# A change to a kernel

A Trainium2 kernel in raw Bass. Each change is traced through the code before it is run; then its result is given, and at the end why.

## The inputs

From the reference program:

~~~python
kernel_name = 'mk_seq_preln_d1_jaxref_r4_5c7816'
_drawn_inputs = setup_inputs
def setup_inputs(seed: int=0):
    np.random.seed(seed)
    _w = jnp.asarray
    def _L0_attn_setup():
        import jax, jax.numpy as jnp
        import numpy as np
        B, S, H = (2, 512, 512)
        NH, HD = (16, H // 16)
        WINDOW = 256
        THETA = 10000.0
        EPS = 1e-06
        def rmsnorm(x, w):
            var = jnp.mean(jnp.square(x), axis=-1, keepdims=True)
            return x * jax.lax.rsqrt(var + EPS) * w
        def rope(x, cos, sin):
            d2 = x.shape[-1] // 2
            x1, x2 = (x[..., :d2], x[..., d2:])
            c = cos[None, :, None, :]
            s = sin[None, :, None, :]
            return jnp.concatenate([x1 * c - x2 * s, x2 * c + x1 * s], axis=-1)
        key = jax.random.key(seed)
        k1, k2, k3 = jax.random.split(key, 3)
        sc = 1.0 / np.sqrt(H)
        return {'hidden_states': jax.random.normal(k1, (B, S, H), dtype=jnp.float32), 'Wqkv': jax.random.normal(k2, (H, 3 * H), dtype=jnp.float32) * sc, 'q_norm_w': jnp.ones((H,), dtype=jnp.float32), 'k_norm_w': jnp.ones((H,), dtype=jnp.float32), 'Wo': jax.random.normal(k3, (H, H), dtype=jnp.float32) * sc}
    _L0_attn_in = _L0_attn_setup()
    def _L0_ffn_setup():
        import jax, jax.numpy as jnp
        import numpy as np
        def ternary_quantize(t, threshold, scale):
            return jnp.where(t > threshold, scale, jnp.where(t < -threshold, -scale, 0.0)).astype(t.dtype)
        key = jax.random.key(seed)
        k1, k2, k3 = jax.random.split(key, 3)
        B, S, D = (4, 1024, 512)
        x = jax.random.normal(k1, (B, S, D), dtype=jnp.float32)
        weight = jax.random.normal(k2, (D, D), dtype=jnp.float32) * 0.02
        rram_variation = jax.random.normal(k3, (D, D), dtype=jnp.float32) * 0.05
        return {'x': x, 'weight': weight, 'rram_variation': rram_variation}
    _L0_ffn_in = _L0_ffn_setup()
    _d = {'L0_attn_hidden_states': _L0_attn_in['hidden_states'], 'L0_attn_Wqkv': _L0_attn_in['Wqkv'], 'L0_attn_q_norm_w': _L0_attn_in['q_norm_w'], 'L0_attn_k_norm_w': _L0_attn_in['k_norm_w'], 'L0_attn_Wo': _L0_attn_in['Wo'], 'L0_ffn_weight': _L0_ffn_in['weight'], 'L0_ffn_rram_variation': _L0_ffn_in['rram_variation']}
    _x0 = _d['L0_attn_hidden_states']
    _d['L0_attn_hidden_states'] = jax.random.normal(jax.random.fold_in(jax.random.key(seed), 1), (1, 2048, 512), dtype=_x0.dtype)
    del _x0
    return _d
def setup_inputs(seed=0):
    import zlib
    import numpy as np
    out = dict(_drawn_inputs(seed))
    spreads = {'L0_attn_q_norm_w': (1.0, 0.2), 'L0_attn_k_norm_w': (1.0, 0.2)}
    factors = {}
    for name, (base, spread) in spreads.items():
        noise = np.random.default_rng([zlib.crc32(name.encode()), seed]).standard_normal(out[name].shape)
        drawn = base * np.exp(spread * noise) if base else spread * noise
        out[name] = jnp.asarray(drawn.astype(out[name].dtype))
    for name, factor in factors.items():
        out[name] = (out[name] * factor).astype(out[name].dtype)
    return out
~~~

## The kernel

This version passes the check below. Parts that the changes do not touch are left out, as marked.

~~~python
from contextlib import ExitStack
import numpy as np
import concourse.bass as bass
from concourse import mybir
F32 = mybir.dt.float32
F32R = mybir.dt.float32r
BF16 = mybir.dt.bfloat16
U32 = mybir.dt.uint32
ALU = mybir.AluOpType
ACT = mybir.ActivationFunctionType
AX_X = mybir.AxisListType.X
P = 128
SEQ, DIM = 2048, 512
HEADS, HEAD_DIM = 16, 32
HALF = HEAD_DIM // 2
WINDOW = 256
TILES = SEQ // P
CHUNKS = DIM // P
GROUP = 512
GT = GROUP // P
GROUPS = SEQ // GROUP
PAIRS = TILES // 2
STEPS = HEADS * PAIRS
STACKED = 3 * HEAD_DIM
MAXROWS = 2
NSTACK = 3
ST_LAG = 10
PV_LAG = 11
# ... lines 29 to 36 left out
    def done(self, instruction):
        return instruction.then_inc(self.sem, 1)
    def wait(self, engine, i):
        if i >= 0:
            engine.wait_ge(self.sem, i + 1)
class Arrivals:
    def __init__(self, sem, parts=1):
        self.sem, self.parts = sem, parts
    def sent(self, instruction):
        return instruction.then_inc(self.sem, 16)
    def wait(self, engine, use):
        if use >= 0:
            engine.wait_ge(self.sem, 16 * self.parts * (use + 1))
def build(nc, x_d, wqkv_d, qkw_d, wo_d, wf_d, rram_d, cos_d, sin_d, ident_d, out_d):
    ctx = ExitStack()
    with ctx:
        def sb(name, shape, dt=F32):
            return ctx.enter_context(nc.sbuf_tensor(name, shape, dt))
        def steps(name):
            return Steps(ctx.enter_context(nc.semaphore(name)))
        def arrivals(name, parts=1):
            return Arrivals(ctx.enter_context(nc.semaphore(name)), parts)
        sum_scr = nc.dram_tensor("sum_scr", [2, HEADS, SEQ // 2], F32, kind="Internal").ap()
        rec_scr = nc.dram_tensor("rec_scr", [2, HEADS, SEQ // 2], F32, kind="Internal").ap()
        qk_scr = nc.dram_tensor("qk_scr", [2, HEADS, 3, HEAD_DIM, SEQ], F32, kind="Internal").ap()
# ... lines 62 to 64 left out
        wqk = region_w[:, 0:8192].rearrange("p (s k n) -> p s k n", s=2, k=CHUNKS)
# ... lines 66 to 72 left out
        region_t = sb("region_t", [P, 8192], F32R)
        x_t = [region_t[:, 4096 * i:4096 * (i + 1)].rearrange("p (s k t) -> p s k t", s=2, k=CHUNKS)
               for i in range(2)]
        wo = region_t[:, 0:4096].rearrange("p (s k n) -> p s k n", s=2, k=CHUNKS)
        wf = region_t[:, 4096:8192].rearrange("p (s k n) -> p s k n", s=2, k=CHUNKS)
        region_o = sb("region_o", [P, 8192])
        qk_raw = region_o[:, 0:4096].rearrange("p (k n) -> p k n", k=CHUNKS)
        v_raw = region_o[:, 4096:6144].rearrange("p (k n) -> p k n", k=CHUNKS)
        rope = region_o[:, 0:2048].rearrange("p (i t) -> p i t", i=4)
        unit = region_o[:, 2048:6144].rearrange("p (i t) -> p i t", i=8)
        square = region_o[:, 6144:7168].rearrange("p (i t) -> p i t", i=2)
        sqsum = region_o[:, 7168:8192].rearrange("p (i t) -> p i t", i=2)
        o_t = region_o[:, :].rearrange("p (c t) -> p c t", c=CHUNKS)
        v = sb("v", [P, TILES, DIM])
        region_m = sb("region_m", [P, 5120])
        x_in = region_m[:, 0:2048].rearrange("p (i n) -> p i n", i=GT)
# ... lines 89 to 91 left out
        o_stage = region_m[:, 3072:4096].rearrange("p (i t) -> p i t", i=2)
        x3 = region_m[:, 0:2048].rearrange("p (i n) -> p i n", i=4)
        x1 = region_m[:, 2048:4096].rearrange("p (i n) -> p i n", i=4)
        y3 = region_m[:, 4096:5120].rearrange("p (i n) -> p i n", i=2)
        normed = sb("normed", [P, 4, GROUP])
        out_stage = normed
        half_h = sb("half_h", [P, 4, GROUP], F32R)
        last_h = region_t[:, 0:2048].rearrange("p (i t) -> p i t", i=4)
        stage_w = sb("stage_w", [P, 2, 1024])
        rec_bc = sb("rec_bc", [P, SEQ])
        last_n = rec_bc[:, :].rearrange("p (i t) -> p i t", i=4)
        diag = sb("diag", [P, 2, GROUP])
        ident = sb("ident", [P, P])
        ident_bf = sb("ident_bf", [P, P], BF16)
        ones = sb("ones", [P, P])
        mask = sb("mask", [P, 2, P])
        qkw = sb("qkw", [P, 8])
        ln_bias = sb("ln_bias", [P, 2])
        stats = sb("stats", [P, GT, 6])
        mean_var = sb("mean_var", [P, GT, 2])
        dev = sb("dev", [P, GT])
        rstd = sb("rstd", [P, GT])
        rms_dev = sb("rms_dev", [P, 2, GT])
        rms_rec = sb("rms_rec", [P, 2, GT])
# ... lines 116 to 121 left out
        below = stage_w[:, 0, 0:DIM].bitcast(BF16).rearrange("p (i n) -> p i n", i=2)
        xq = stage_w[:, 1, 0:DIM].bitcast(BF16).rearrange("p (i n) -> p i n", i=2)
        psum = ctx.enter_context(nc.psum_tensor("psum", [P, 8, 512], F32))
        BANK_XT, BANK_SUMS, BANK_PAIR, BANK_RMS = 0, 1, 2, 6
        BANK_ST, BANK_O = 4, 6
# ... lines 127 to 134 stand in the diff
        a_half = [arrivals(f"a_half{i}", 3) for i in range(4)]
        w_high, w_low = steps("w_high"), steps("w_low")
        bn, aggr, ln_dev, ln_rstd, xhat = (steps(n) for n in ("bn", "aggr", "ln_dev", "ln_rstd", "xhat"))
        xtr, xt_high, xt_low = steps("xtr"), steps("xt_high"), steps("xt_low")
        qk_mm, v_mm, v_out = steps("qk_mm"), steps("v_mm"), steps("v_out")
        roped, squared, rotated, sq_added = steps("roped"), steps("squared"), steps("rotated"), steps("sq_added")
        sq_mm, r_dev, r_rec, diag_s, rms_mm = (steps(n) for n in ("sq_mm", "r_dev", "r_rec", "diag_s", "rms_mm"))
        scaled, q_high, q_low, k_low = steps("scaled"), steps("q_high"), steps("q_low"), steps("k_low")
        a_stack = [[arrivals(f"a_stack{i}{half}", 3) for half in range(2)] for i in range(NSTACK)]
        a_ones = [arrivals(f"a_ones{i}") for i in range(NSTACK)]
        a_rows = [arrivals(f"a_rows{i}") for i in range(2)]
        a_stage = [arrivals(f"a_stage{i}", 3) for i in range(2)]
        a_sums, a_recs, a_bc = arrivals("a_sums"), arrivals("a_recs"), arrivals("a_bc", 4)
        a_wraw = [arrivals(f"a_wraw{i}") for i in range(2)]
        a_wraw2 = [arrivals(f"a_wraw2{i}", 2) for i in range(2)]
# ... lines 150 to 155 left out
        a_x3 = [arrivals(f"a_x3{i}") for i in range(4)]
        a_out = [arrivals(f"a_out{i}") for i in range(4)]
        o_high, o_low, wo_mm, x1_s = steps("o_high"), steps("o_low"), steps("wo_mm"), steps("x1_s")
# ... lines 159 to 165 left out
        def pair_free(engine, n):
# ... lines 167 to 169 left out
            if p < 4:
                roped.wait(engine, 4 * (4 * g + p) + 3)
# ... lines 172 to 182 stand in the diff
            return normed[:, n % 4, :].bitcast(F32R) if n < 8 * GROUPS - 4 else last_n[:, n % 4, :].bitcast(F32R)
        def buffer_free(engine, n):
            if n < 8 * GROUPS - 4:
                a_half[n % 4].wait(engine, n // 4 - 1)
        def low_wait(engine, n):
            if n in LOW_DVE:
                k_low.wait(engine, LOW_DVE.index(n))
# ... lines 190 to 195 left out
        LOW_DVE = [8 * GROUPS - 4, 8 * GROUPS - 3]
# ... lines 197 to 199 left out
        STAGED = {4 * c + 4 + PV_LAG: c for c in range(2 * HEADS)}
        after = {2 * c + half: 32 * c + 28 + PV_LAG + 6 * half for c in range(CHUNKS) for half in range(2)}
        LOAD_SUMS = {n + 2: u for u, n in after.items()}
        RECIP = {n + 5 + 2 * (u % 2): u for u, n in after.items()}
# ... lines 204 to 209 stand in the diff
        @block.sync
        def _(eng):
            def load_x(g):
                for i in range(GT):
                    a_x.sent(eng.dma_start(x_in[:, i, :], x_tiles[GT * g + i]))
            def load_wo(k):
                if k >= 2:
                    wo_low.wait(eng, k - 2)
                a_wraw[k % 2].sent(eng.dma_start(stage_w[:, k % 2, 0:DIM], wo_d[P * k:P * (k + 1), :]))
            def load_trig(g):
                cols = slice(GROUP * g, GROUP * (g + 1))
                a_trig[g % 2].sent(eng.dma_start(trig[:, g % 2, 0, :], cos_d[:, cols]))
                a_trig[g % 2].sent(eng.dma_start(trig[:, g % 2, 1, :], sin_d[:, cols]))
            def store_half(g, c):
                n = 8 * g + c
                qk, hg, half = c // 4, (c // 2) % 2, c % 2
                for s in range(3):
# ... lines 227 to 229 left out
                        low_wait(eng, n)
                    dst = qk_scr[qk, 8 * hg:8 * hg + 8, s, HALF * half:HALF * (half + 1),
# ... lines 232 to 244 stand in the diff
            a_zero.sent(eng.dma_start(ones_scr[MAXROWS:rest, :], rec_bc[0:rest - MAXROWS, :]))
            const_set.wait(eng, 3)
            a_zero.sent(eng.dma_start(ones_scr[0:MAXROWS, :].rearrange("r (b t) -> (r b) t", t=P),
                                      ones[0:MAXROWS * SEQ // P, :]))
            xhat.wait(eng, GT - 1)
            load_x(1)
            for k in range(2):
                load_wo(k)
            for g in range(GROUPS):
                if g + 1 < GROUPS:
                    roped.wait(eng, 16 * (g - 1) + 15)
                    load_trig(g + 1)
                if g:
                    for c in range(4, 8):
                        store_half(g - 1, c)
                if g + 2 < GROUPS:
                    xhat.wait(eng, GT * (g + 1) + 3)
                    load_x(g + 2)
                if g + 1 < GROUPS:
                    for c in range(4):
                        store_half(g, c)
            def load_stack(h, half):
                i = h % NSTACK
                cols = slice(half_from(h), SEQ) if half else slice(0, half_from(h))
# ... lines 269 to 271 left out
                else:
                    rows = P
                    a_zero.wait(eng, 0)
                    if i < 2:
                        qk_mm.wait(eng, 8 * GROUPS - 1)
                    else:
                        v_mm.wait(eng, TILES - 1)
                    if half == 0:
                        a_ones[i].sent(eng.dma_start(f32(k_stack[i][STACKED:P, :]), ones_scr))
                a_stack[i][half].sent(eng.dma_start(f32(q_stack[i][STACKED:rows, cols]),
# ... lines 282 to 285 left out
            for i in range(2):
                a_half[i].wait(eng, 2 * (GROUPS - 1) - 1)
# ... lines 288 to 290 left out
            for i in range(2):
                a_half[i].wait(eng, 2 * GROUPS - 1)
            load_stack(0, 1)
            load_stack(1, 0)
            def load_x3(t):
                if t >= 4:
                    x1_s.wait(eng, t - 4)
                a_x3[t % 4].sent(eng.dma_start(x3[:, t % 4, :], x_tiles[t]))
            for s in range(LAST):
                if s in M_TR:
# ... lines 301 to 303 left out
                    dst = q_stack[h % NSTACK][STACKED:STACKED + MAXROWS, 1024 * half:1024 * (half + 1)]
                    a_rows[c % 2].sent(eng.dma_start(f32(dst), f32(max_rows[:, c % 2, :])))
                if s == 6:
                    load_stack(1, 1)
                if s in (8, 12):
                    load_stack(2, (8, 12).index(s))
                if s in (7, 9, 11, 13):
                    store_half(GROUPS - 1, {7: 6, 9: 7, 11: 2, 13: 3}[s])
                if s == 20:
                    for i in range(2, 4):
                        a_half[i].wait(eng, 2 * GROUPS - 1)
# ... lines 315 to 318 left out
                if s in STAGED:
                    c = STAGED[s]
                    h, half = divmod(c, 2)
# ... lines 322 to 334 stand in the diff
                    a_recs.wait(eng, u)
                    o_done.wait(eng, 2 * (u - 2) + 1)
                    for h in range(4):
                        a_bc.sent(eng.dma_start(
                            rec_bc[HEAD_DIM * h:HEAD_DIM * (h + 1), 1024 * half:1024 * (half + 1)],
                            rec_scr[half, 4 * c + h:4 * c + h + 1, :].to_broadcast([HEAD_DIM, SEQ // 2])))
                if s in LOAD_SUMS:
                    u = LOAD_SUMS[s]
                    c, half = divmod(u, 2)
                    a_stage[half].wait(eng, 4 * c + 3)
                    recd.wait(eng, u - 2)
                    a_sums.sent(eng.dma_start(sums[:, u % 2, :], sum_scr[half, 4 * c:4 * c + 4, :].rearrange(
                        "h (i t) -> (h i) t", t=32)))
                if s in RECIP:
                    u = RECIP[s]
                    c, half = divmod(u, 2)
# ... lines 351 to 361 stand in the diff
                if s + 8 in TERN:
                    k = TERN.index(s + 8)
# ... lines 364 to 367 left out
                    a_wraw2[k % 2].sent(eng.dma_start(stage_w[:, k % 2, 0:DIM], wf_d[P * k:P * (k + 1), :]))
                    a_wraw2[k % 2].sent(eng.dma_start(stage_w[:, k % 2, DIM:2 * DIM], rram_d[P * k:P * (k + 1), :]))
            for t in range(TILES):
                if t + 4 < TILES:
                    load_x3(t + 4)
                if t >= 3:
                    out_s.wait(eng, t - 3)
                    a_out[(t - 3) % 4].sent(eng.dma_start(out_tiles[t - 3], out_stage[:, (t - 3) % 4, :]))
            for t in range(TILES - 3, TILES):
                out_s.wait(eng, t)
                a_out[t % 4].sent(eng.dma_start(out_tiles[t], out_stage[:, t % 4, :]))
            for i in range(4):
                a_out[i].wait(eng, TILES // 4 - 1)
        @block.tensor
        def _(eng):
# ... lines 383 to 411 stand in the diff
                if g == 0:
                    wv_high.wait(eng, CHUNKS - 1)
                    wv_low.wait(eng, CHUNKS - 1)
                j = 0
                for k in range(CHUNKS):
                    for a, b in SPLIT:
                        last = nc.tensor.matmul(psum[:, BANK_PAIR + 2 * (n % 2) + e, :],
                                                x_t[g % 2][:, b, k, P * i:P * (i + 1)],
                                                wv[:, a, k, :], start=(j == 0), stop=(j == 11))
                        j += 1
                v_mm.done(last)
            def sum_squares(g, s):
                sq_added.wait(eng, 6 * g + 3 * s + 2)
                r_dev.wait(eng, 2 * g + s - 1)
                for i in range(GT):
                    last = nc.tensor.matmul(psum[:, BANK_SUMS, i:i + 1], sqsum[:, s, P * i:P * (i + 1)],
                                            ones[:, 0:1], start=True, stop=True)
                sq_mm.done(last)
            def spread_rms(g, s):
                diag_s.wait(eng, GT * (2 * g + s) + GT - 1)
                if g:
                    scaled.wait(eng, 8 * (g - 1) + 4 * s + 3)
                rms_mm.done(nc.tensor.matmul(psum[:, BANK_RMS + s, :], ones[:, :], diag[:, s, :],
                                             start=True, stop=True))
            a_const.wait(eng, 0)
# ... lines 437 to 439 left out
            for g in range(GROUPS):
                xt_high.wait(eng, GT * g + 3)
                xt_low.wait(eng, GT * g + 3)
# ... lines 443 to 456 left out
            def scores(n):
# ... lines 458 to 465 left out
                elif n == 0:
                    r_dev.wait(eng, 2 * GROUPS - 1)
                    xt_low.wait(eng, TILES - 1)
# ... lines 469 to 471 left out
                for e in range(2):
                    qt = 2 * j + e
                    k0 = max(0, qt - 2)
                    last = nc.tensor.matmul(psum[:, 2 * (n % 2) + e, P * (k0 - qt + 2):3 * P],
# ... lines 476 to 486 left out
            def scores_t(n):
# ... lines 488 to 493 left out
                for e in range(2):
# ... lines 495 to 497 left out
                    last = nc.tensor.matmul(psum[:, BANK_ST + e, 0:P * (q1 - kt)],
# ... lines 499 to 501 left out
            def times_v(n):
# ... lines 503 to 505 left out
                if n % 4 == 0:
                    staged.wait(eng, c - 2)
                    if n == 0:
                        scaled.wait(eng, 8 * GROUPS - 1)
                cols = slice(P * (n % 4), P * (n % 4 + 1))
                for b in range(3):
                    for e in range(2):
# ... lines 513 to 517 left out
                        for r, w in ((2 * e, v[:, kt, HEAD_DIM * h:HEAD_DIM * (h + 1)]),
                                     (2 * e + 1, ones[:, 0:HEAD_DIM])):
                            last = nc.tensor.matmul(psum[32 * r:32 * r + 32, BANK_O + c % 2, cols], w, probs,
# ... lines 521 to 523 left out
            for s in range(STEPS + PV_LAG):
                if 0 <= s - ST_LAG < STEPS:
                    scores_t(s - ST_LAG)
                if s < STEPS:
                    scores(s)
                else:
                    if s - 2 < STEPS:
# ... lines 531 to 533 left out
                if s in W_TR:
                    k, d0 = transpose_w(W_TR[s])
                    for e in range(2):
                        last = nc.tensor.transpose(psum[:, 2 * (s % 2) + e, 3 * P:4 * P],
                                                   w_fold[:, k % 2, P * (d0 + e):P * (d0 + e + 1)], ident[:, :])
                    w_tr.done(last)
                if 0 <= s - PV_LAG < STEPS:
                    times_v(s - PV_LAG)
            def project_o(t, chunks):
                g, i = divmod(t, GT)
                if chunks[0] == 0:
                    if t >= 4:
                        x1_s.wait(eng, t - 4)
                    elif t == 0:
                        wo_high.wait(eng, CHUNKS - 1)
# ... lines 549 to 556 stand in the diff
                                                start=(c == 0 and a + b == 0), stop=(c == CHUNKS - 1 and a == 1))
                if chunks[-1] == CHUNKS - 1:
                    wo_mm.done(last)
            def transpose_xq(t):
# ... lines 561 to 564 left out
                for c in range(CHUNKS):
                    last = nc.tensor.transpose(psum[:, BANK_XQ + t % 2, 0:DIM // 2].bitcast(BF16)[:, P * c:P * (c + 1)],
                                               xq[:, t % 2, P * c:P * (c + 1)], ident_bf[:, :])
                xq_tr.done(last)
            def ffn(t):
# ... lines 570 to 574 left out
                else:
                    expd.wait(eng, 2 * STEPS - 1)
                j = 0
                for c in range(CHUNKS):
                    for a in range(2):
                        last = nc.tensor.matmul(psum[:, BANK_FFN + t % 2, :], xq_t[t % 2][:, c, :], wf[:, a, c, :],
                                                start=(j == 0), stop=(j == 7))
                        j += 1
                ffn_mm.done(last)
            m_row.wait(eng, 2 * HEADS - 1)
            for t in range(GT):
                project_o(t, range(CHUNKS - 1))
            for t in range(TILES + 3):
                if t < TILES:
                    project_o(t, range(CHUNKS - 1 if t < GT else 0, CHUNKS))
# ... lines 590 to 594 left out
        def _(eng):
            const_set.wait(eng, 3)
            def ln_sqrt(g):
                aggr.wait(eng, GT * g + 3)
                ln_rstd.wait(eng, g - 1)
                ln_dev.done(nc.scalar.activation(dev[:, :], mean_var[:, :, 1], ACT.Sqrt, bias=ln_bias[:, 0:1]))
            def high_x(t):
                xtr.wait(eng, t)
                g, i = divmod(t, GT)
# ... lines 604 to 610 stand in the diff
                    qk_mm.wait(eng, 8 * g + c)
                    m = 4 * g + p - 1
                    if m >= 0:
                        sq_added.wait(eng, 3 * (m // 2) + (0 if m % 2 == 0 else 2))
                    squared.done(nc.scalar.activation(square[:, half, :],
                                                      psum[:, BANK_PAIR + 2 * ((6 * g + p) % 2) + half, :],
                                                      ACT.Square))
            def rms_sqrt(g, s):
# ... lines 619 to 622 left out
                r_dev.done(nc.scalar.activation(rms_dev[:, s, :], psum[:, BANK_SUMS, 0:GT], ACT.Sqrt,
                                                bias=ln_bias[:, 1:2], scale=1.0 / DIM))
            def evacuate_v(g, p, e):
                t = GT * g + 2 * p + e
                v_mm.wait(eng, t)
                v_out.done(nc.scalar.copy(v[:, t, :], psum[:, BANK_PAIR + 2 * ((6 * g + 4 + p) % 2) + e, :]))
            def high_qk(g, c):
                n = 8 * g + c
                scaled.wait(eng, n)
# ... lines 632 to 642 stand in the diff
                for p in range(4):
                    squares(g, p)
                    if p == 2:
                        rms_sqrt(g, 0)
                    if g + 1 < GROUPS:
                        high_x(GT * (g + 1) + p)
# ... lines 649 to 657 stand in the diff
                    high_qk(g, 2 * e)
                    high_qk(g, 2 * e + 1)
                rms_sqrt(g, 1)
                for e in range(2):
                    evacuate_v(g, 1, e)
                    if g + 1 == GROUPS:
                        high_qk(g, 4 + 2 * e)
                        high_qk(g, 5 + 2 * e)
            def exponentials(n):
                h, j = head_pair(n)
                pv.wait(eng, n - 3)
                if n == 0:
                    xtr.wait(eng, TILES - 1)
                    roped.wait(eng, 16 * GROUPS - 1)
                for e in range(2):
                    st.wait(eng, 2 * n + e)
                    cols = P * min(3, TILES - 2 * j - e)
                    expd.done(nc.scalar.activation(prob[:, n % NPT, e, 0:cols], psum[:, BANK_ST + e, 0:cols],
                                                   ACT.Exp, scale=SCALE))
            def stage(c):
                pv.wait(eng, 4 * c + 3)
                if c >= 2:
                    a_stage[c % 2].wait(eng, c // 2 - 1)
                staged.done(nc.scalar.copy(o_stage[:, c % 2, :], psum[:, BANK_O + c % 2, :]))
            def high_o(g, chunks):
                for c in chunks:
                    o_done.wait(eng, GROUPS * c + g)
                    if g < 2 and c == 0:
                        st.wait(eng, TILES * (HEADS - 2 + g) - 1)
                    if g >= 2:
                        wo_mm.wait(eng, GT * (g - 2) + 3)
                    o_high.done(nc.scalar.copy(o_split[g % 2][:, 0, c, :], o_t[:, c, GROUP * g:GROUP * (g + 1)]))
            for s in range(STEPS + PV_LAG + 2):
                if 0 <= s - ST_LAG < STEPS:
# ... lines 692 to 694 left out
                if s in EARLY_O:
                    high_o(0, [EARLY_O.index(s)])
                if s in WO_S:
                    k = WO_S.index(s)
                    if k == 0:
                        for i in range(4):
# ... lines 701 to 710 stand in the diff
                    dev3.done(nc.scalar.activation(dev[:, t % 4:t % 4 + 1], mean_var[:, t % 4, 1:2], ACT.Sqrt,
                                                   bias=ln_bias[:, 0:1]))
                if 0 <= t - 2 < TILES:
# ... lines 714 to 716 left out
                    xq_out.done(nc.scalar.copy(
                        xq_t[u % 2][:, :, :],
                        psum[:, BANK_XQ + u % 2, 0:DIM // 2].bitcast(BF16).rearrange("p (c t) -> p c t", c=CHUNKS)))
        @block.gpsimd
        def _(eng):
# ... lines 722 to 758 left out
            for g in range(GROUPS):
# ... lines 760 to 765 left out
                for c in range(4):
                    low_qk(g, c)
# ... lines 768 to 774 stand in the diff
                if n + ST_LAG - 2 in EARLY_O:
                    low_o(0, EARLY_O.index(n + ST_LAG - 2))
# ... lines 777 to 781 left out
                if j < PAIRS - 1:
                    far = prob[:, n % NPT, :, 2 * P:3 * P]
# ... lines 784 to 793 stand in the diff
            def ln_stats(g):
                for i in range(GT):
                    a_x.wait(eng, g)
                    xhat.wait(eng, GT * (g - 1) + i)
                    bn.done(vec.bn_stats(stats[:, i, :], x_in[:, i, :]))
                for i in range(GT):
                    bn.wait(eng, GT * g + i)
                    aggr.done(vec.bn_aggr(mean_var[:, i, :], stats[:, i, :]))
            def ln_recip(g):
                ln_dev.wait(eng, g)
                ln_rstd.done(vec.reciprocal(rstd[:, :], dev[:, :]))
            def normalise(t):
                g, i = divmod(t, GT)
                ln_rstd.wait(eng, g)
                xtr.wait(eng, t - 2)
                xhat.done(vec.tensor_scalar(x_hat[:, t % 2, :], x_in[:, i, :], mean_var[:, i, 0:1],
                                            rstd[:, i:i + 1], ALU.subtract, ALU.mult))
            def low_x(t):
# ... lines 812 to 824 stand in the diff
                    roped.done(vec.scalar_tensor_tensor(rope[:, i, :], psum[:, banks + half, :],
                                                        qkw[:, 2 * p + half:2 * p + half + 1],
                                                        trig[:, g % 2, s, :], ALU.mult, ALU.mult))
            def rms_recip(g, s):
                m = 2 * g + s
                r_dev.wait(eng, m)
                r_rec.done(vec.reciprocal(rms_rec[:, s, :], rms_dev[:, s, :]))
# ... lines 832 to 834 left out
                for i in range(GT):
                    diag_s.done(vec.tensor_scalar(diag[:, s, P * i:P * (i + 1)], ident[:, :],
                                                  rms_rec[:, s, i:i + 1], None, ALU.mult))
            def scale_qk(g, c):
# ... lines 839 to 842 left out
                scaled.done(vec.tensor_tensor(f32(low_buffer(n)), unit[:, c, :], psum[:, BANK_RMS + s, :],
                                              ALU.mult))
            def low_w(k):
# ... lines 846 to 862 stand in the diff
                if more:
                    ln_stats(g + 1)
                    ln_recip(g + 1)
                    normalise(t)
                    normalise(t + 1)
                for p in range(4):
                    rope_products(g, p)
                    if more:
                        low_x(t + p)
                        if p < 2:
                            normalise(t + 2 + p)
# ... lines 874 to 880 stand in the diff
                                                          ALU.subtract))
                    if p == 2:
# ... lines 883 to 886 left out
            def fill(h):
                if h == 0:
                    r_dev.wait(eng, 2 * GROUPS - 1)
                else:
                    maxed.wait(eng, PAIRS * h - 2)
                filled.done(vec.memset(psum[:, 0:2, 0:P], LOWEST))
            def merge(n):
# ... lines 894 to 898 left out
                merged.done(vec.copy_predicated(psum[:, 2 * (n % 2):2 * (n % 2) + 2, 0:P], mask[:, :, :].bitcast(U32),
                                                psum[:, 2 * (n % 2):2 * (n % 2) + 2, 2 * P:3 * P]))
# ... lines 901 to 913 left out
            def split_maxima(c):
# ... lines 915 to 918 left out
                cols = neg_max[:, h % 2, PAIRS * half:PAIRS * (half + 1)]
# ... lines 920 to 940 left out
            def split_wf(i, s):
                k, d0 = i // 2, 2 * (i % 2)
                w_tr.wait(eng, i)
                for e in range(2):
                    src = psum[:, 2 * (s % 2) + e, 3 * P:4 * P]
# ... lines 946 to 954 left out
            def divide(i):
                c, g = divmod(i, GROUPS)
                cols = slice(GROUP * g, GROUP * (g + 1))
# ... lines 958 to 1064 left out
~~~

## The check

Each version is built for the chip and then run in the instruction-level simulator with its race detector on. The run must end, and the outputs must be finite and agree with the reference within bounds. A version can fail by a data race, a semaphore race, a deadlock, NaN or inf, wrong values, a read of memory that it has not written, or a refusal by the build. The simulator fills memory that was never written with NaN and refuses most reads of bytes that still belong to an earlier tile.

## Change 1, to the kernel above

~~~diff
--- before.py
+++ after.py
@@ -127,8 +127,9 @@
         BANK_WO, BANK_XQ, BANK_FFN = 0, 6, 4
         zero_set, a_zero = steps("zero_set"), arrivals("a_zero", 3)
         const_set, mask_set, ident_cast = steps("const_set"), steps("mask_set"), steps("ident_cast")
-        a_const = arrivals("a_const", 2)
-        a_w = [[arrivals(f"a_w{part}{k}") for k in range(CHUNKS)] for part in range(2)]
+        a_const, a_qkw = arrivals("a_const"), arrivals("a_qkw")
+        a_wqk = [arrivals(f"a_wqk{p}") for p in range(4)]
+        a_wv = arrivals("a_wv")
         wv_high, wv_low = steps("wv_high"), steps("wv_low")
         a_x = arrivals("a_x", GT)
         a_trig = [arrivals(f"a_trig{i}", 2) for i in range(2)]
@@ -172,11 +173,14 @@
                 squared.wait(engine, 8 * g + 2 * p + 1)
             else:
                 v_out.wait(engine, 4 * g + 2 * (p - 4) + 1)
-        def w_halves(k):
+        def w_halves(p):
             for half in range(2):
-                yield (qk_raw[:, k, :].rearrange("c (g h x f) -> c x g h f", g=4, x=2, f=HALF)[:, half],
-                       lambda s, half=half: wqk[:, s, k, :].rearrange(
-                           "c (g x h f) -> c x g h f", g=4, x=2, f=HALF)[:, half])
+                yield (qk_raw[:, :, 256 * p:256 * (p + 1)].rearrange(
+                           "c k (h x f) -> c x k h f", x=2, f=HALF)[:, half],
+                       lambda s, half=half: wqk[:, s, :, 256 * p + P * half:256 * p + P * (half + 1)].rearrange(
+                           "c k (h f) -> c k h f", f=HALF))
+        def xt_bank(t):
+            return (BANK_XT, BANK_RMS, BANK_RMS + 1, BANK_SUMS)[t] if t < GT else BANK_XT
         def high_buffer(n):
             return half_h[:, n % 4, :] if n < 8 * GROUPS - 4 else last_h[:, n % 4, :]
         def low_buffer(n):
@@ -204,6 +208,8 @@
         SPREAD = {n + 7 + 2 * (u % 2): u for u, n in after.items()}
         DIVIDE = {n + 11 + 2 * (u % 2) + q: 2 * u + q for u, n in after.items() for q in range(2)}
         EARLY_O = [STEPS - 3, STEPS + 1, STEPS + 5]
+        SPLIT_O = [(0, 0), (0, 1), (0, 2), (1, 0), (1, 1), (1, 2), (0, 3), (1, 3)] + [
+            (g, c) for g in (2, 3) for c in range(CHUNKS)]
         LAST = STEPS + 32
         WO_S = [16, 20, 24, 28]
         block = ctx.enter_context(nc.Block())
@@ -232,13 +238,14 @@
                                  GROUP * g:GROUP * (g + 1)]
                     a_half[n % 4].sent(eng.dma_start(dst, f32(high_buffer(n) if high else low_buffer(n))))
             load_x(0)
-            for dst, src in ((ident, ident_d), (qkw, qkw_d)):
-                a_const.sent(eng.dma_start(dst[:, :], src))
-            for k in range(CHUNKS):
-                a_w[0][k].sent(eng.dma_start(qk_raw[:, k, :], wqkv_d[P * k:P * (k + 1), 0:2 * DIM]))
+            a_const.sent(eng.dma_start(ident[:, :], ident_d))
+            w_rows = wqkv_d.rearrange("(k p) n -> p k n", p=P)
+            for p in range(4):
+                cols = slice(256 * p, 256 * (p + 1))
+                a_wqk[p].sent(eng.dma_start(qk_raw[:, :, cols], w_rows[:, :, cols]))
+            a_qkw.sent(eng.dma_start(qkw[:, :], qkw_d))
             load_trig(0)
-            for k in range(CHUNKS):
-                a_w[1][k].sent(eng.dma_start(v_raw[:, k, :], wqkv_d[P * k:P * (k + 1), 2 * DIM:3 * DIM]))
+            a_wv.sent(eng.dma_start(v_raw, w_rows[:, :, 2 * DIM:3 * DIM]))
             zero_set.wait(eng, 0)
             rest = P - STACKED
             a_zero.sent(eng.dma_start(zero_scr, rec_bc[0:rest, :]))
@@ -322,13 +329,13 @@
                     staged.wait(eng, c)
                     tokens = slice(1024 * half, 1024 * (half + 1))
                     rows = HEAD_DIM * (h % 4)
+                    dst = sum_scr[half, h, :].rearrange("(j e t) -> e j t", e=2, t=P)
+                    src = o_stage[HEAD_DIM:HEAD_DIM + 65:64, c % 2, :].rearrange("p (j t) -> p j t", t=P)
+                    a_stage[c % 2].sent(eng.dma_start(dst, src))
                     for e in range(2):
                         dst = o_t[rows:rows + HEAD_DIM, h // 4, tokens].rearrange("p (j e t) -> p e j t", e=2, t=P)
                         src = o_stage[64 * e:64 * e + HEAD_DIM, c % 2, :].rearrange("p (j t) -> p j t", t=P)
                         a_stage[c % 2].sent(eng.dma_start(dst[:, e], src))
-                    dst = sum_scr[half, h, :].rearrange("(j e t) -> e j t", e=2, t=P)
-                    src = o_stage[HEAD_DIM:HEAD_DIM + 65:64, c % 2, :].rearrange("p (j t) -> p j t", t=P)
-                    a_stage[c % 2].sent(eng.dma_start(dst, src))
                 if s in SPREAD:
                     u = SPREAD[s]
                     c, half = divmod(u, 2)
@@ -351,11 +358,11 @@
                     recd.wait(eng, u)
                     a_recs.sent(eng.dma_start(rec_scr[half, 4 * c:4 * c + 4, :].rearrange("h (i t) -> (h i) t", t=32),
                                               recs[:, u % 2, :]))
-                if s == STEPS + PV_LAG + 1:
+                if s in (STEPS + PV_LAG + 1, STEPS + PV_LAG + 3):
                     expd.wait(eng, 2 * STEPS - 1)
                     selected.wait(eng, 2 * STEPS - HEADS - 1)
                     pv.wait(eng, STEPS - 1)
-                    for t in range(4):
+                    for t in ((0, 1) if s == STEPS + PV_LAG + 1 else (2, 3)):
                         load_x3(t)
                 if s + 6 in WO_S[2:]:
                     load_wo(WO_S.index(s + 6))
@@ -383,29 +390,27 @@
             SPLIT = ((0, 0), (0, 1), (1, 0))
             def transpose_x(t):
                 xhat.wait(eng, t)
-                xt_high.wait(eng, t - 1)
-                xt_low.wait(eng, t - 1)
+                if t >= GT:
+                    xt_high.wait(eng, t - 1)
+                    xt_low.wait(eng, t - 1)
                 for k in range(CHUNKS):
-                    last = nc.tensor.transpose(psum[:, BANK_XT, P * k:P * (k + 1)],
+                    last = nc.tensor.transpose(psum[:, xt_bank(t), P * k:P * (k + 1)],
                                                x_hat[:, t % 2, P * k:P * (k + 1)], ident[:, :])
                 xtr.done(last)
             def project_qk(g, p):
                 n = 6 * g + p
                 pair_free(eng, n)
-                order = [(half, k) for half in range(2) for k in range(CHUNKS)]
-                if n == 0:
-                    order = [(half, k) for k in range(CHUNKS) for half in range(2)]
-                for half, k in order:
-                    if n == 0 and half == 0:
-                        w_high.wait(eng, 2 * k + 1)
-                        w_low.wait(eng, 2 * k + 1)
-                    for a, b in SPLIT:
-                        w = wqk[:, a, k, 256 * p + P * half:256 * p + P * (half + 1)]
-                        last = nc.tensor.matmul(psum[:, BANK_PAIR + 2 * (n % 2) + half, :], w,
-                                                x_t[g % 2][:, b, k, :], start=(k == 0 and a + b == 0),
-                                                stop=(k == CHUNKS - 1 and a == 1))
-                    if k == CHUNKS - 1:
-                        qk_mm.done(last)
+                for half in range(2):
+                    if g == 0:
+                        w_high.wait(eng, 2 * p + half)
+                        w_low.wait(eng, 2 * p + half)
+                    for k in range(CHUNKS):
+                        for a, b in SPLIT:
+                            w = wqk[:, a, k, 256 * p + P * half:256 * p + P * (half + 1)]
+                            last = nc.tensor.matmul(psum[:, BANK_PAIR + 2 * (n % 2) + half, :], w,
+                                                    x_t[g % 2][:, b, k, :], start=(k == 0 and a + b == 0),
+                                                    stop=(k == CHUNKS - 1 and a == 1))
+                    qk_mm.done(last)
             def project_v(g, p, e):
                 n, i = 6 * g + 4 + p, 2 * p + e
                 pair_free(eng, n)
@@ -549,8 +554,8 @@
                         wo_low.wait(eng, CHUNKS - 1)
                         maxed.wait(eng, STEPS - 1)
                 for c in chunks:
-                    o_high.wait(eng, CHUNKS * g + c)
-                    o_low.wait(eng, CHUNKS * g + c)
+                    o_high.wait(eng, SPLIT_O.index((g, c)))
+                    o_low.wait(eng, SPLIT_O.index((g, c)))
                     for a, b in SPLIT:
                         last = nc.tensor.matmul(psum[:, BANK_WO + t % 4, :],
                                                 o_split[g % 2][:, a, c, P * i:P * (i + 1)], wo[:, b, c, :],
@@ -604,7 +609,7 @@
                 if g >= 2:
                     v_mm.wait(eng, GT * (g - 2) + 3)
                 xt_high.done(nc.scalar.copy(x_t[g % 2][:, 0, :, P * i:P * (i + 1)],
-                                            psum[:, BANK_XT, :].rearrange("p (k t) -> p k t", k=CHUNKS)))
+                                            psum[:, xt_bank(t), :].rearrange("p (k t) -> p k t", k=CHUNKS)))
             def squares(g, p):
                 for half in range(2):
                     c = 2 * p + half
@@ -632,11 +637,14 @@
                 buffer_free(eng, n)
                 q_high.done(nc.scalar.copy(high_buffer(n), f32(low_buffer(n))))
             ln_sqrt(0)
-            for k in range(CHUNKS):
-                high_x(k)
-                a_w[0][k].wait(eng, 0)
-                for raw, kept in w_halves(k):
+            def high_w(p):
+                a_wqk[p].wait(eng, 0)
+                for raw, kept in w_halves(p):
                     w_high.done(nc.scalar.copy(kept(0), raw))
+            high_w(0)
+            for t in range(GT):
+                high_x(t)
+            high_w(1)
             for g in range(GROUPS):
                 if g + 1 < GROUPS:
                     ln_sqrt(g + 1)
@@ -649,9 +657,11 @@
                     if p < 2 and g:
                         high_qk(g - 1, 4 + 2 * p)
                         high_qk(g - 1, 5 + 2 * p)
-                    if p == 1 and g == 0:
+                    if p < 2 and g == 0:
+                        high_w(2 + p)
+                    if p == 2 and g == 0:
+                        a_wv.wait(eng, 0)
                         for k in range(CHUNKS):
-                            a_w[1][k].wait(eng, 0)
                             wv_high.done(nc.scalar.copy(wv[:, 0, k, :], v_raw[:, k, :]))
                 for e in range(2):
                     evacuate_v(g, 0, e)
@@ -701,10 +711,12 @@
                             a_half[i].wait(eng, 2 * GROUPS - 1)
                     a_wraw[k % 2].wait(eng, k // 2)
                     wo_high.done(nc.scalar.copy(wo[:, 0, k, :], stage_w[:, k % 2, 0:DIM]))
+            high_o(1, range(CHUNKS - 1))
             high_o(0, [CHUNKS - 1])
+            high_o(1, [CHUNKS - 1])
             for t in range(TILES + 2):
                 if t < TILES:
-                    if t % GT == 1 and t // GT + 1 < GROUPS:
+                    if t % GT == 1 and 1 < t // GT + 1 < GROUPS:
                         high_o(t // GT + 1, range(CHUNKS))
                     aggr3.wait(eng, t)
                     rstd3.wait(eng, t - 4)
@@ -768,7 +780,7 @@
             for c in range(4, 8):
                 low_qk(GROUPS - 1, c)
             def low_o(g, c):
-                o_high.wait(eng, CHUNKS * g + c)
+                o_high.wait(eng, SPLIT_O.index((g, c)))
                 o_low.done(nc.gpsimd.tensor_tensor(o_split[g % 2][:, 1, c, :], o_t[:, c, GROUP * g:GROUP * (g + 1)],
                                                    f32(o_split[g % 2][:, 0, c, :]), ALU.subtract))
             for n in range(STEPS):
@@ -784,10 +796,8 @@
                     selected.done(nc.gpsimd.affine_select(out=far, in_=far, compare_op=ALU.is_ge, fill=0.0,
                                                           base=WINDOW - 1 - 2 * P, pattern=[[0, 2], [-1, P]],
                                                           channel_multiplier=1))
-            low_o(0, CHUNKS - 1)
-            for g in range(1, GROUPS):
-                for c in range(CHUNKS):
-                    low_o(g, c)
+            for g, c in SPLIT_O[CHUNKS - 1:]:
+                low_o(g, c)
         @block.vector
         def _(eng):
             vec = nc.vector
@@ -812,13 +822,14 @@
                 g, i = divmod(t, GT)
                 xt_high.wait(eng, t)
                 xt_low.done(vec.tensor_tensor(x_t[g % 2][:, 1, :, P * i:P * (i + 1)],
-                                              psum[:, BANK_XT, :].rearrange("p (k t) -> p k t", k=CHUNKS),
+                                              psum[:, xt_bank(t), :].rearrange("p (k t) -> p k t", k=CHUNKS),
                                               f32(x_t[g % 2][:, 0, :, P * i:P * (i + 1)]), ALU.subtract))
             def rope_products(g, p):
                 m = 4 * g + p
                 banks = BANK_PAIR + 2 * ((6 * g + p) % 2)
                 squared.wait(eng, 8 * g + 2 * p + 1)
                 a_trig[g % 2].wait(eng, g // 2)
+                a_qkw.wait(eng, 0)
                 for i, (half, s) in enumerate(((0, 0), (1, 1), (1, 0), (0, 1))):
                     if m:
                         rotated.wait(eng, 2 * (m - 1) + i // 2)
@@ -846,17 +857,18 @@
                 for i, (raw, kept) in enumerate(w_halves(k)):
                     w_high.wait(eng, 2 * k + i)
                     w_low.done(vec.tensor_tensor(kept(1), raw, f32(kept(0)), ALU.subtract))
-            a_const.wait(eng, 0)
-            ident_cast.done(vec.tensor_copy(ident_bf[:, :], ident[:, :]))
             ln_stats(0)
             ln_recip(0)
             normalise(0)
             normalise(1)
-            for k in range(CHUNKS):
-                low_x(k)
-                if k < 2:
-                    normalise(2 + k)
-                low_w(k)
+            low_w(0)
+            for t in range(GT):
+                low_x(t)
+                if t < 2:
+                    normalise(2 + t)
+            low_w(1)
+            a_const.wait(eng, 0)
+            ident_cast.done(vec.tensor_copy(ident_bf[:, :], ident[:, :]))
             for g in range(GROUPS):
                 more = g + 1 < GROUPS
                 t = GT * (g + 1)
@@ -874,7 +886,9 @@
                     if p < 2 and g:
                         scale_qk(g - 1, 4 + 2 * p)
                         scale_qk(g - 1, 5 + 2 * p)
-                    if p == 1 and g == 0:
+                    if p < 2 and g == 0:
+                        low_w(2 + p)
+                    if p == 2 and g == 0:
                         for k in range(CHUNKS):
                             wv_high.wait(eng, k)
                             wv_low.done(vec.tensor_tensor(wv[:, 1, k, :], v_raw[:, k, :], f32(wv[:, 0, k, :]),
~~~

### Trace

1. The hunks, in order:
 - Semaphores: `a_const` drops to one part and `a_qkw` takes the other; `a_wqk[0..3]` and `a_wv` replace `a_w`.
 - `w_halves(p)` now spans all k for one 256-column block. `xt_bank` gives banks 0, 6, 7, 1 to tiles 0 to 3.
 - `SPLIT_O` fixes the order of `o_high`/`o_low`.
 - sync: Wqk is loaded in four column blocks, and V in one DMA.
 - sync: the sum DMA goes before the two o_t DMAs. `load_x3` is split between steps STEPS+12 and STEPS+14.
 - PE: `transpose_x` drops its `xt_high`/`xt_low` waits for t < 4. `project_qk` waits per p and half when g == 0. `project_o` waits by `SPLIT_O.index`.
 - ACT: `high_w(0)`, then x tiles, then `high_w(1)`. `high_w(2)` and `high_w(3)` run inside group 0, and wv at p == 2. `high_o(1, ...)` is hoisted.
 - Pool: `low_o` follows `SPLIT_O`.
 - DVE: `low_x` uses `xt_bank`, `rope_products` waits for `a_qkw`, `low_w(2)`/`low_w(3)` run inside group 0, wv at p == 2, and `ident_cast` is later.

2. Do the new weight views agree? Raw is `qk_raw[:, :, 256*p:...]` split as (h x f), with h=8, x=2, f=16, and one x selected: shape [128, 4, 8, 16]. Kept is columns `256*p + 128*half` of every k, split as (h f): shape [128, 4, 8, 16]. The old form placed x outside h in each 256 group, which is the same mapping. There are three free dims per operand, which fits the three 3-D patterns that the Trainium skill's page on DVE scalar operands and state gives `s3s3d3_tt`. The DMA shapes are [128, 4, 256] on both sides. Views and shapes close.

3. Do the counts agree? `high_w(p)` makes increments 2p and 2p+1 of `w_high`. `low_w(p)` waits for 2p+i, and `project_qk(0, p)` for 2p+half. For p=3 that is index 7, and eight increments exist. `a_wqk[p]` and `a_wv` get 16 each, with one part. These close.

4. Tiles 0 to 3: can a transpose hit a bank in use? The banks are 0, 6, 7, 1, all distinct. `normalise(2)` waits for `xtr` 0 before x_hat slot 0 is reused. ACT reads the bank after `xtr` t, and DVE reads it after `xt_high` t. Tile 4 returns to bank 0 and waits for `xt_high`/`xt_low` 3. Bank 1's next writer (`sum_squares`) and banks 6 and 7's next writer (`spread_rms`) come inside the group loop, after `xt_high.wait(eng, GT * g + 3)` and the same wait on `xt_low`. This closes.

5. Which bytes do the late weight blocks occupy? `qk_raw = region_o[:, 0:4096]` with four k rows of 1024, so k=0 is 0:1024, k=1 is 1024:2048, k=2 is 2048:3072 and k=3 is 3072:4096. Block p=2 is columns 512:768 of each k: 512:768, 1536:1792, 2560:2816, 3584:3840. Block p=3 is 768:1024, 1792:2048, 2816:3072, 3840:4096.
 The same region holds `rope = region_o[:, 0:2048]`, four slots of 512, and `unit = region_o[:, 2048:6144]`. Rope slot 1 is 512:1024 and slot 3 is 1536:2048. They cover the k=0 and k=1 parts of both p=2 and p=3. The diff does not move any of these views.

6. When is rope first written? In group 0 DVE runs `rope_products(0, 0)`, which writes `rope[:, i, :]` for i = 0..3. It waits for `squared` 1, `a_trig[0]` and `a_qkw`; the `rotated` wait is skipped since m = 0. Before the group loop DVE has done only `low_w(0)` and `low_w(1)`. `low_w(2)` comes after `rope_products(0, 0)`, and `low_w(3)` after `rope_products(0, 1)`.
 ACT runs `squares(0, 0)`, giving squared 0 and 1, then `high_x(4)`, then `high_w(2)`, which reads all of block 2.

7. Is the ACT read of `high_w(2)` ordered before the DVE write of rope slots 1 and 3? Rope's waits are satisfied by `squares(0, 0)`, which is before `high_w(2)` on ACT, so nothing holds DVE for it. In the other direction, `high_w` waits only for `a_wqk[p]`, and `high_x(4)` for `xtr` 4. The printed body of `transpose_x(4)` needs `xhat` 4 and `xt_high`/`xt_low` 3, all made before `rope_products`. PE's issue order in group 0 is left out, but no placement could put `high_w(2)` before rope: it runs after the very increment that releases rope. The copy and the write overlap with no edge protecting the data.
 The old loop waited on `w_high` 2k+i for every k before the group loop, so every raw byte had been read before rope. That protection is gone.

8. Even on a schedule where ACT reads early, `low_w(2)` reads raw on DVE after four rope writes by the same queue, so the k=0 and k=1 low parts would be taken from rope products. The weights of K's heads would be wrong. The DMA `a_wqk[2]` also writes these bytes. DVE does not wait for `a_wqk[2]` itself before rope: its wait for `w_high` 3 covers `a_wqk[0]` and `a_wqk[1]`.

9. Is v_raw affected too? It is 4096:6144, which is unit slots 4 to 7, of which pair 2 would use 4 and 5. The wv copies now run at p == 2, after `rope_products(0, 2)`, while earlier they preceded it in DVE order. The Pool lines that write `unit` are left out, so this remains a second likely overlap, not needed for the verdict.

10. O order: ACT issues (0,0..2), then (1,0..2), (0,3), (1,3), then g=2 at t=5 and g=3 at t=9. That is `SPLIT_O` exactly. Pool issues three early `low_o`, at n = 117, 121, 125, then `SPLIT_O[3:]`. `project_o(0..3, [3])` waits for index 6, and ACT's earlier entries need only `o_done` and `st` 239. No cycle. `high_o(2)` still waits for `wo_mm` 3.

11. Output staging: three DMAs per use of `a_stage`, only permuted, and every wait is for the full count. The `load_x3` split keeps its three waits and one semaphore per slot. Both close. `ident_bf` is cast later but still on DVE, long before the xq transposes.

12. Could a deadlock come first? `low_w(2)` follows `low_x(4)`, so PE must issue `transpose_x(4)` before `project_qk(0, 2)`; that order is in left-out lines and is not decided here. The fault in step 7 stands on printed lines and is met at group 0, pair 0: ACT and DVE touch region_o 512:1024 and 1536:2048 without ordering. Wrong weights would follow, but the race detector should report the overlap first. The forecast is a data race.

Verdict before the run: it fails with a data race (chance of passing: 3 in 100).

### Result

The version failed with a data race.

~~~text
RaceCondition: Single-core race (core 0)
READ(region_o) without proper synchronization with prior op WRITE(region_o) which is DVE instruction #35, but this READ is only synchronized with DVE instructions through #32.
Prior Instruction I-6838 : DVE TensorScalarPtr out=[dt.float32@region_o_set+512:[[8192, 128], [1, 512]]] in=[dt.float32@psum_set+1536:[[4096, 128], [1, 512]], dt.float32@qkw_set+1:[[8, 128], [1, 1]], dt.float32@region_m_set+3584:[[5120, 128], [1, 512]]] op0=AluOpType.mult reverse0=False op1=AluOpType.mult reverse1=False apply_transpose=False is_tensor_scalar_addr=False is_scalar_tensor_tensor=True is_tensor_tensor_scan=False negate_second_output=False  update:S[roped]++1
Current Instruction I-4996 : ACT TensorCopy wait:S[a_wqk2]>=16 out=[dt.float32r@region_w_set+512:[[12288, 128], [1024, 4], [1, 128]]] in=[dt.float32@region_o_set+512:[[8192, 128], [1024, 4], [32, 8], [1, 16]]]  update:S[w_high]++1
~~~

## Trying a fix

Steps 5 to 7 found this: prior I-6838 is DVE's write of rope slot 1 at region_o+512, and current I-4996 is ACT's `high_w(2)` copy from +512. Raw blocks need bytes that `rope` and `unit` never take; late tiles of `v` supply them, for step 9's `v_raw` too.

~~~diff
--- before.py
+++ after.py
@@ -77,6 +77,4 @@
         wf = region_t[:, 4096:8192].rearrange("p (s k n) -> p s k n", s=2, k=CHUNKS)
         region_o = sb("region_o", [P, 8192])
-        qk_raw = region_o[:, 0:4096].rearrange("p (k n) -> p k n", k=CHUNKS)
-        v_raw = region_o[:, 4096:6144].rearrange("p (k n) -> p k n", k=CHUNKS)
         rope = region_o[:, 0:2048].rearrange("p (i t) -> p i t", i=4)
         unit = region_o[:, 2048:6144].rearrange("p (i t) -> p i t", i=8)
@@ -85,4 +83,6 @@
         o_t = region_o[:, :].rearrange("p (c t) -> p c t", c=CHUNKS)
         v = sb("v", [P, TILES, DIM])
+        v_raw = v[:, 4:8, :]
+        qk_raw = v[:, 8:16, :].rearrange("p (k a) n -> p k (a n)", k=CHUNKS)
         region_m = sb("region_m", [P, 5120])
         x_in = region_m[:, 0:2048].rearrange("p (i n) -> p i n", i=GT)
~~~

`evacuate_v` overwrites tiles 4 to 7 in group 1 and 8 to 15 from group 2. It waits for `v_mm`, which follows PE's waits for all `w_high`, `w_low`, `wv_high` and `wv_low`, so every raw read precedes its overwrite. Shapes and space stay the same. The risks are a left-out use of `v`, and the left-out PE order: transposes 4 and 5 must precede the projections that need late weights. A pass is likely. Chance of passing: 85 in 100.

The patched version passed the check.

The run confirms that the four raw Wqk blocks and V can sit in `v` tiles 4 to 15 (not run on a chip). It cures the fault and gives up nothing: no wait is added and the late splits stay. It does not show that moving `v_raw` was needed, since no run tested that line alone. Splitting blocks 2 and 3 ahead of the group loop would also cure the reported race, but give up that part of the change.

## Why change 1 failed

The rule, from the message and the code: a buffer may be overwritten only by a write that is ordered after the reads of its old bytes. Before the change, DVE waited for every `w_high` before the group loop, so ACT had read all raw Wqk before rope began.

A chip would be harmed (not run): even if ACT read early, `low_w(2)` comes after the four rope writes in DVE's own program, which the code settles.

The trace in hindsight. The forecast was right. Steps 5 to 7 decided it, and they hold.

Step 8 also found that `low_w(2)` reads rope products; the patched version does not have this. Step 9's `unit` overlap rested on left-out lines; the failing run does not reach it, and the patched version removes it by moving `v_raw`. Step 12's PE order rested on left-out lines; since the patch leaves that order alone and the patched version runs to the end, that doubt is settled.

To carry over. When staging reads are moved later, into a loop, and the staging buffer is an alias of loop scratch, list the byte ranges of each late block and check that the first scratch write to those bytes is ordered after the block's last read, by a wait or by another chain of order.
